# A change to a kernel

A Trainium2 kernel in raw Bass. Each change is traced through the code before it is run; then its result is given, and at the end why.

## The inputs

The reference program's inputs, by name, type and shape:

~~~text
L0_attn_x: float32 [2, 1024, 512]
L0_attn_log_decay: float32 [16]
L0_attn_Wq: float32 [512, 512]
L0_attn_Wk: float32 [512, 512]
L0_attn_Wv: float32 [512, 512]
L0_attn_Wo: float32 [512, 512]
L0_attn_Wg1: float32 [512, 32]
L0_attn_Wg2: float32 [32, 512]
L0_attn_norm_w: float32 [512]
L0_ffn_W1: float32 [2048, 512]
L0_ffn_W2: float32 [512, 2048]
L0_ffn_W3: float32 [2048, 512]
L1_attn_z: float32 [4, 512, 512]
L1_attn_W_bc: float32 [128, 512]
L1_attn_W_dt: float32 [512, 64]
L1_attn_b_dt: float32 [512]
L1_attn_A_log: float32 [512, 32]
L1_attn_D_param: float32 [512]
L1_ffn_w_gate_up: float32 [4096, 512]
L1_ffn_w_down: float32 [512, 2048]
~~~

## The kernel

This version passes the check below. Parts that the changes do not touch are left out, as marked.

~~~python
from contextlib import ExitStack
import concourse.bass as bass
from concourse import mybir
F32 = mybir.dt.float32
F32R = mybir.dt.float32r
BF16 = mybir.dt.bfloat16
I32 = mybir.dt.int32
ALU = mybir.AluOpType
ACT = mybir.ActivationFunctionType
P = 128
D = 512
KD = D // P
# ... lines 13 to 15 left out
NT = TOK // TT
# ... lines 17 to 76 left out
def attention_phase(nc, joint, w13a, en, cn, w13b, w13x, x_dram, aw_d, ld_tok, ld_feat, ld_cols, wg1_d, wg2_d, nw_d, w2n, w2h):
    with ExitStack() as ctx:
# ... lines 79 to 118 left out
        s_x = [p.sem(f"x_in{t}") for t in range(NT)]
# ... lines 120 to 149 left out
        ITEMS = sum(PER_ROUND, [])
# ... lines 151 to 153 left out
        def by_dve(items):
            return sum(n in ("kT", "wo", "mb") for n in items)
# ... lines 156 to 158 left out
        class Round:
            def __init__(self, t):
                self.t, self.prev, self.items = t, t - 1, PER_ROUND[t]
                self.first, self.tail, self.norms_x = t == 0, t == NT, self.items is NEXT
                self.base = sum(len(items) for items in PER_ROUND[:t])
# ... lines 164 to 182 left out
        with nc.Block() as block:
            @block.sync
            def _(sp):
                def load_x(t):
                    sp.dma_start(x[:, :, t * TT:(t + 1) * TT], x_dram[:, :, t * TT:(t + 1) * TT]).then_inc(s_x[t], 16)
# ... lines 188 to 433 left out
            def _(act):
# ... lines 435 to 452 left out
                def body(rd):
# ... lines 454 to 576 left out
                    else:
                        for i in range(1, NT):
                            act.wait_ge(s_x[i], 16)
# ... lines 580 to 704 left out
                        low_of_normed()
                    if rd.norms_x:
                        dve.wait_ge(s_ln, KD * (t - 1))
                    for c in range(CPT):
                        dve.wait_ge(s_pj, rd.done("kT", c))
                        dve.tensor_tensor(kd[:, c, :], rd.bank("kT", c), kdec[:, :], ALU.mult)\
                           .then_inc(s_dt, 1)
                    dve.wait_ge(*rd.out("gate", KD - 1))
                    dve.wait_ge(s_st, (CPT + 1) * t + 1)
                    for c in range(CPT):
                        n = CPT * t + c
                        for j in range(HPT):
                            dve.wait_ge(s_sc, HPT * n + j + 1)
                            dve.tensor_tensor(pr[:, j], scores[j], dmask[:, j], ALU.mult).then_inc(s_pr, 1)
                        dve.wait_ge(s_u, n + 1)
                        for m in range(KD):
                            mm = dve.scalar_tensor_tensor(out=st[:, m], in0=st[:, m], scalar=cdec[:, m:m + 1],
                                                          in1=u_ps[:, m], op0=ALU.mult, op1=ALU.add)
                        mm.then_inc(s_st, 1)
                        if not rd.first:
                            add_outputs(WO_BESIDE[c])
                        dve.wait_ge(s_o, n + 1)
                        gated = sig[:, :, c * CH:(c + 1) * CH]
                        dve.scalar_tensor_tensor(out=gated, in0=gated, scalar=1.0, in1=o_ps[:, :, :],
                                                 op0=ALU.add, op1=ALU.mult).then_inc(s_og, 1)
                        dve.wait_ge(s_st, n + t + 2)
                for rd in ROUNDS:
                    body(rd)
QD = P // NS
QB = 32 // QD
JB = P // 32
SPO = JB * QB
NO = NT * KD
STEPS = NO * SPO
AHEAD = 3
SMOOTH = 3
PIECES = 6 * HC
PER_PASS = UNITS * PIECES
CHUNKS = 2 * NT * NC
LAST_UNIT = 2 * NT * UNITS - 1
FIRST_TICK = -24
SCAN_TICK, SCAN_SPAN = 118, 536
LAST_TICK = 2 * NT * PER_PASS + 24
ALONE = (UNITS, LAST_UNIT + 1)
DOWN_PIECES = [(m, part) for m in range(KD) for part in range(HC // 2)]
PIECE_AT, GATE_END, UP_END, DOWN_END = {}, {}, {}, {}
def put(tick, kind, unit, which):
    PIECE_AT[tick] = kind, unit, which
    if kind == "down":
        if which[1] == HC // 2 - 1:
            DOWN_END[unit, which[0]] = tick
    elif which % 4 == 1:
        GATE_END[HC * unit + which // 4] = tick
    elif which % 4 == 3:
        UP_END[HC * unit + which // 4] = tick
for u_ in range(LAST_UNIT + 2):
    t_ = PIECES * u_
    if u_ in ALONE:
        down_at_ = list(range(2 * KD))
        order_ = sorted(DOWN_PIECES, key=lambda d: d[1])
    else:
        down_at_ = [4 * m + 2 + part for m, part in DOWN_PIECES]
        order_ = DOWN_PIECES
    if u_:
        for pos_, d_ in zip(down_at_, order_):
            put(t_ + pos_, "down", u_ - 1, d_)
    if u_ <= LAST_UNIT:
        for i_, pos_ in enumerate(pos for pos in range(PIECES) if pos not in down_at_):
            put(t_ + pos_, "gate_up", u_, i_)
ADD_TICK = {key: tick + (key[0] + 1 not in ALONE) for key, tick in DOWN_END.items()}
ADD_AT = {tick: key for key, tick in ADD_TICK.items()}
NORM_TILE = (2, 3, 0, 1, 0, 2, 3, 1, 0, 2, 1, 3, 2, 3)
NORM_SCRATCH = (1, 1, 0, 1, 1, 0, 1, 1, 0, 0, 1, 1, 0, 0)
PASSES_BEFORE_NORM = (0, 0, 1, 2, 2, 3, 4, 4, 5, 5, 6, 6, 7, 7)
NORM_WIDE = (2, 2, 2, 2, 1, 2, 2, 1, 1, 1, 1, 2, 2, 2)
NORM_BEFORE_FFN = (None, None, 0, 1, 4, 7, 9, 11)
NORM_AFTER_SCAN = NORM_BEFORE_FFN[NT:]
NORM_BEFORE_SCAN = (2, 3, 5, 6)
NORM_AT_END = (8, 10, 12, 13)
AT_ONCE = (NORM_BEFORE_SCAN[0], NORM_AT_END[-1])
# ... lines 785 to 795 stand in the diff
STATES_TICK = ((113, 114), (233, 235), (330, 332), (426, 428))
SOFT_TICK = ((108, (0,)), (114, (1, 2, 3)))
LOG_TICK = (None, 230, 331, 427)
PARTS_TICK = ((109, 123, 132, 141), (231, 240, 249, 258), (332, 342, 352, 362), (428, 436, 443, 450))
PARTS_STEPS = (0, 1, 2, 1, 3, 4, 5, 7)
PARTS_STEPS_FIRST = (0, 0, 0, 0, 0, 0, 0, 1)
PRE_TICK = (34, 58, 66, 74, 82) + tuple(126 + 22 * i for i in range(NC - 5))
def silu_stays(tick):
    return tick < SILU_UNTIL or tick >= SILU_FROM
def at_tick(ticks):
    return {tick: i for i, tick in enumerate(ticks)}
def at_tick_by_m(ticks, step=None):
    return {tick + (0 if step is None else (PARTS_STEPS if t or m else PARTS_STEPS_FIRST)[step]): (t, m)
            for t, row in enumerate(ticks) for m, tick in enumerate(row)}
def stretch(start, width):
    return [start + k // width for k in range(KD)]
MEAN_PARTS_AT = {tick: e for e, tick in MEAN_PARTS_TICK.items()}
MEAN_AT = {tick: e for e, tick in MEAN_TICK.items()}
VAR_PARTS_AT, VAR_AT = at_tick(VAR_PARTS_TICK), at_tick(VAR_TICK)
CENTRE_AT, SQUARE_AT, SCALE_AT, FIRST_SQUARE = {}, {}, {}, {}
for e_, w_ in enumerate(NORM_WIDE):
# ... lines 817 to 823 stand in the diff
    for k_, tick_ in enumerate(squares_):
        SQUARE_AT.setdefault(tick_, []).append((e_, k_))
    for k_, tick_ in enumerate([VAR_TICK[e_]] * KD if e_ in AT_ONCE else stretch(VAR_TICK[e_] + 1, w_)):
        SCALE_AT.setdefault(tick_, []).append((e_, k_))
SCALE_TICK_END = {e: VAR_TICK[e] if e in AT_ONCE else VAR_TICK[e] + 1 + (KD - 1) // w for e, w in enumerate(NORM_WIDE)}
SPLIT_AT = {b_ + k_: (p_, k_) for p_, b_ in enumerate(SPLIT_TICK) if p_ for k_ in range(KD)}
RANK_AT = at_tick(RANK_TICK)
RANK_COPY_AT = {tick + (t > 0): t for t, tick in enumerate(RANK_TICK)}
DT_AT = at_tick_by_m(DT_TICK)
STATES_AT = at_tick_by_m(STATES_TICK)
SIZE_AT, INPUT_AT, HIGH_AT, DELTA_STORE_AT, REST_AT, MID_AT, LOW_AT, PARTS_STORE_AT = (
    at_tick_by_m(PARTS_TICK, step) for step in range(8))
SOFT_AT = {tick: (0, ms) for tick, ms in SOFT_TICK}
EXP_AT = {tick if t_ or ms == (0,) else DT_TICK[0][KD - 1]: (t_, ms) for tick, (t_, ms) in SOFT_AT.items()}
EXP_AT.update({tick + 1: (t_, (m_,)) for tick, (t_, m_) in DT_AT.items() if t_})
LOG_AT = {LOG_TICK[t_] + min(m_, 2): (t_, (2, 3) if m_ == 2 else (m_,)) for t_ in range(1, NT) for m_ in range(KD - 1)}
NORM_IN_SCAN = [e for e, tick in enumerate(VAR_TICK) if SCAN_TICK <= tick < SCAN_TICK + SCAN_SPAN - 1]
PRE_AT = at_tick(PRE_TICK)
SILU_AT, HIDDEN_AT, H_SPLIT_AT = ({tick + n: idx for idx, tick in ends.items()}
                                  for ends, n in ((GATE_END, 1), (UP_END, 1), (UP_END, 2)))
W13_HIGH_AT = {UP_END[idx - 2] + 1: idx for idx in range(2, NC)}
RAW13_AT = {tick + 2: idx + 2 for tick, idx in W13_HIGH_AT.items() if idx + 2 < NC}
W2_HIGH_AT = {PIECES * u + tick: HC * u + c for u in range(UNITS) for c, tick in enumerate((1, 4, 9, 12) if u else (3, 9, 13, 18))}
RAW2_AT = {tick + 2: idx + 2 for tick, idx in W2_HIGH_AT.items() if idx + 2 < NC}
W13_STORE_AT = {tick + 3: idx for tick, idx in W13_HIGH_AT.items()}
W13_LOAD_AT = {}
W2_LOAD_AT = {}
for idx_ in range(NC, CHUNKS):
    for branch_, ends_ in enumerate((GATE_END, UP_END)):
        W13_LOAD_AT.setdefault(ends_[idx_ - 2] + 1, []).append((idx_, branch_))
for u_ in range(UNITS, LAST_UNIT + 1):
    for m_ in range(KD):
        W2_LOAD_AT.setdefault(DOWN_END[u_ - 1 - (u_ == UNITS), m_] + 1, []).append((u_, m_))
PARTS_BEFORE_NORM = [sum(low < FIRST_SQUARE[e] for low in LOW_AT) for e in range(len(NORM_TILE))]
def bank_of(name, key):
    if name == "down":
        return key[1] if key[0] + 1 in ALONE else 0
    return 3 if name in ("mean_parts", "mean", "var_parts", "var") and key == NORM_AFTER_SCAN[-1] else 0
TURN, TURNS = {}, [0, 0, 0, 0]
for tick_ in range(FIRST_TICK, LAST_TICK):
    for name_, at_ in (("mean_parts", MEAN_PARTS_AT), ("mean", MEAN_AT), ("var_parts", VAR_PARTS_AT), ("var", VAR_AT), ("rank", RANK_AT), ("states", STATES_AT), ("dt", DT_AT)):
        if tick_ in at_:
            b_ = bank_of(name_, at_[tick_])
            TURN[name_, at_[tick_]] = TURNS[b_]
            TURNS[b_] += 1
    if tick_ in ADD_AT:
        b_ = bank_of("down", ADD_AT[tick_])
        TURN["down", ADD_AT[tick_]] = TURNS[b_]
        TURNS[b_] += 1
SHARED_BANK_AT = (MEAN_PARTS_AT, MEAN_AT, VAR_PARTS_AT, VAR_AT, STATES_AT, DT_AT, RANK_AT, RANK_AT, RANK_AT)
OTHER_WORK = [sum(tick in at for at in SHARED_BANK_AT) for tick in range(SCAN_TICK + SCAN_SPAN + SMOOTH)]
STEP_SHARE = [1 + sum(OTHER_WORK[tick - SMOOTH:tick + SMOOTH + 1]) / (2 * SMOOTH + 1)
              for tick in range(SCAN_TICK, SCAN_TICK + SCAN_SPAN) for half in range(2)]
STEP_AT = {}
def place_steps():
    scale, reached, s = STEPS / sum(STEP_SHARE), 0.0, 0
    for i, share in enumerate(STEP_SHARE):
        if reached >= s and s < STEPS:
            STEP_AT[SCAN_TICK + i // 2, i % 2] = s
            s += 1
        reached += share * scale
    assert s == STEPS
place_steps()
NO_STEP = -10 ** 6
def step_at(tick, half):
    if SCAN_TICK <= tick < SCAN_TICK + SCAN_SPAN:
        return STEP_AT.get((tick, half), NO_STEP)
    if half:
        return NO_STEP
    return tick - SCAN_TICK if tick < SCAN_TICK else tick - SCAN_TICK - SCAN_SPAN + STEPS
def tile_of(o):
    return o // KD
def place(s):
    o, q = divmod(s, SPO)
    return o, q // JB, q % JB
def column(s):
    o, q = divmod(s, SPO)
    return (o % KD) * SPO + q
def carried(s):
    return tile_of(s // SPO) % TILES_PER_SEQ > 0
def keeps(s):
    return tile_of(s // SPO) % TILES_PER_SEQ < TILES_PER_SEQ - 1
def pairs_kept(s):
    return sum(keeps(2 * i) for i in range(s // 2 + 1))
def trunk_phase(nc, joint, w13a, w2a, w13x, w2b, sel_d, ysel_d, bsel_d, wall_d, wdt_d, fp_d, al_d, out):
# ... lines 909 to 913 left out
    with ExitStack() as ctx:
# ... lines 915 to 965 left out
        s_m, s_c, s_q, s_v, s_r, s_x, s_out = (p.sem(f"norm_{n}") for n in (
            "mean", "centred", "squares", "var", "rstd", "x", "out"))
        s_xh, s_xl = joint.xh, joint.xl
        s_mp, s_vp = p.sem("norm_mean_parts"), p.sem("norm_var_parts")
# ... lines 970 to 991 left out
        with nc.Block() as block:
            @block.sync
            def _(sp):
# ... lines 995 to 1072 left out
                def tile_out(e):
                    t = NORM_TILE[e]
                    for k in range(KD):
                        sp.wait_ge(s_x, KD * e + k + 1)
                        sp.dma_start(out[:, k, tok(t)], x[:, k, tok(t)]).then_inc(s_out, 16)
                constants()
                for tick in range(FIRST_TICK, LAST_TICK):
# ... lines 1080 to 1093 left out
                    for idx, branch in W13_LOAD_AT.get(tick, ()):
                        w13_load(idx, branch)
                    for unit, m in W2_LOAD_AT.get(tick, ()):
# ... lines 1097 to 1118 left out
            def _(pe):
# ... lines 1120 to 1164 left out
                def mean_parts(e):
# ... lines 1166 to 1174 left out
                    mm.then_inc(s_mp, 1)
# ... lines 1176 to 1188 left out
                def rank_of(t, half):
# ... lines 1190 to 1192 left out
                    for k in range(2 * half, 2 * half + 2):
                        pe.wait_ge(s_x, KD * NORM_BEFORE_SCAN[t] + k + 1)
# ... lines 1195 to 1218 left out
                        dt_of(*DT_AT[tick])
                def spread_inputs(pair):
                    s = 2 * pair
                    o, r, first = place(s)
                    if s % SPO == 0:
                        pe.wait_ge(s_ld[o % 2], 16 * 3 * JB * (o // 2 + 1))
                    if s >= NU:
                        pe.wait_ge(s_hs, s - NU + 2)
                    for j in (first, first + 1):
                        rows = slice(j * 32, j * 32 + 3 * 2 * QD)
                        mm = pe.matmul(uu[:, j], sel[rows, r % 2, :], stk[rows, o % 2, r // 2], tile_position=(j * 32, 0))
                    mm.then_inc(s_uu, 1)
                def sum_states(quad):
                    s = JB * quad
                    o, r, _ = place(s)
                    pe.wait_ge(s_hc, s + JB)
                    if r == 0 and o >= 1:
                        pe.wait_ge(s_yo, o)
                    for j in range(JB):
                        mm = pe.matmul(yb[j * 32:(j + 1) * 32, :], ysel[:, 32 - QD * (r + 1):64 - QD * (r + 1)], hc[(s + j) % NC_],
                                       start=(r == 0), stop=(r == QB - 1), skip_group_check=True,
                                       tile_position=(0, j * 32))
                    mm.then_inc(s_ys, 1)
                for tick in range(FIRST_TICK, LAST_TICK):
                    for half in range(2):
                        s = step_at(tick, half)
                        if s >= -1 and s % 2 == 1 and s + 1 < STEPS:
                            spread_inputs((s + 1) // 2)
                        if s >= LAG and (s - LAG) % JB == JB - 1 and s - LAG < STEPS:
                            sum_states((s - LAG) // JB)
                        bank_turn(tick, half)
                        ffn(tick, half)
            @block.scalar
            def _(act):
                def a_neg():
                    act.wait_ge(s_const, 112)
                    act.preload_act_table_set(LOG_EXP)
                    act.activation(a[:, :], a[:, :], ACT.Exp).then_inc(s_a, 1)
                    act.preload_act_table_set(SILU)
                    act.wait_ge(s_a, 1)
                    act.mul(a[:, :], a[:, :], -1.0).then_inc(s_a, 1)
                def w13_high(idx):
                    act.wait_ge(s_raw13[idx % 2], 16 * (idx // 2 + 1))
                    if idx >= W13:
                        act.wait_ge(s_u, idx - W13 + 1)
                        act.wait_ge(s_st13[idx % W13], 16 * (idx // W13))
                    act.copy(w13[idx % W13][:, :, 0], raw13[idx % 2]).then_inc(s_hi13, 1)
                def w2_high(idx):
                    act.wait_ge(s_raw2[idx % 2], 16 * (idx // 2 + 1))
                    raw, mean_of_row = raw2[idx % 2].rearrange("p (m t) -> p m t", m=KD), wmean[:, idx % 2:idx % 2 + 1]
                    unit, c = divmod(idx, HC)
                    if unit >= 2:
                        act.wait_ge(s_y, KD * (unit - 1))
                        act.wait_ge(s_st2[unit - 2], 16 * HC)
                    act.activation(w2_of(unit)[:, :, c, 0], raw, ACT.Copy, scale=-1.0 / D, accum_out=mean_of_row)\
                       .then_inc(s_wm, 1)
                    act.wait_ge(s_wm, idx + 1)
                    act.activation(raw, raw, ACT.Identity, bias=mean_of_row).then_inc(s_wc, 1)
                    act.wait_ge(s_wc, idx + 1)
                    act.copy(w2_of(unit)[:, :, c, 0], raw).then_inc(s_hi2, 1)
                def pre_centre(i):
                    act.wait_ge(s_bl, 16 * i + 16)
                    if i:
                        act.wait_ge(s_bs, 16 * i)
                    act.activation(pre_hl[:, :, 0], pre_raw, ACT.Copy, scale=-1.0 / D, accum_out=wmean[:, 2:3]).then_inc(s_bm, 1)
                    act.wait_ge(s_bm, i + 1)
                    act.activation(pre[:, 0], pre[:, 0], ACT.Identity, bias=wmean[:, 2:3]).then_inc(s_bc2, 1)
                def pre_high(i):
                    act.wait_ge(s_bc2, i + 1)
                    act.copy(pre_hl[:, :, 0].bitcast(F32R), pre_raw).then_inc(s_bh, 1)
                def silu(idx, alone):
                    if not alone:
                        act.preload_act_table_set(SILU)
                    act.wait_ge(s_g, idx + 1)
                    if idx >= RH:
                        act.wait_ge(s_y, KD * ((idx - RH) // HC + 1))
                    act.activation(sg[:, idx % RH], gate[:, :], ACT.Silu).then_inc(s_sg, 1)
                    if not alone:
                        act.preload_act_table_set(LOG_EXP)
                def h_high(idx):
# ... lines 1299 to 1307 stand in the diff
                    act.copy(mean[:, :], bank_for("mean", e)).then_inc(s_bank[bank_of("mean", e)], 1)
                def var_parts(e):
                    act.wait_ge(s_vp, e + 1)
                    if e:
                        act.wait_ge(s_x, KD * e)
                    act.mul(rstd[:, :], bank_for("var_parts", e), HD / D).then_inc(s_bank[bank_of("var_parts", e)], 1)
                def inverse_root(e, between_silus):
                    if between_silus:
                        act.preload_act_table_set(LOG_EXP)
                    act.wait_ge(s_v, e + 1)
                    act.activation(rstd[:, :], bank_for("var", e), ACT.Ln, bias=eps).then_inc(s_bank[bank_of("var", e)], 1)
                    act.wait_ge(*taken("var", e))
                    act.activation(rstd[:, :], rstd[:, :], ACT.Exp, scale=-0.5).then_inc(s_r, 1)
                    if between_silus:
                        act.preload_act_table_set(SILU)
                def square(e, k):
                    if e in ZERO_MEAN:
                        act.wait_ge(*taken("down", (PASS_BEFORE[e] * UNITS + UNITS - 1, k)))
                    else:
                        act.wait_ge(s_c, KD * WITH_MEAN.index(e) + k + 1)
                    if k == 0 and e:
                        act.wait_ge(s_v, e)
                        act.wait_ge(s_u, NC * PASSES_BEFORE_NORM[e])
                        act.wait_ge(s_p3, PARTS_BEFORE_NORM[e])
                    act.activation(squares_of(e)[:, k], x[:, k, tok(NORM_TILE[e])], ACT.Square).then_inc(s_q, 1)
                def x_high(f, k):
                    if f >= 2:
                        act.wait_ge(s_x, KD * NORM_BEFORE_FFN[f] + k + 1)
                    if f >= 2 and k == 0:
                        act.wait_ge(s_u, NC * (f - 1))
                        if f < 2 + NT:
                            act.wait_ge(s_p3, KD * (f - 1))
                            act.wait_ge(s_ds, 16 * KD * (f - 1))
# ... lines 1341 to 1346 stand in the diff
                    if t >= 2:
                        act.wait_ge(s_hc, KD * SPO * (t - 1))
                    act.copy((brep, crep)[i][:, t % 2], bank[:, :]).then_inc(s_bank[0], 1)
                def dt_take(t, m):
                    act.wait_ge(s_dt, KD * t + m + 1)
                    if m == 0:
                        act.wait_ge(s_u, NC * (t + 1))
                    act.activation(soft_of(t)[:, m], bank[:, :], ACT.Abs, bias=bdt[:, m:m + 1]).then_inc(s_ab, 1)
                    act.activation(delta_of(t)[:, m], bank[:, :], ACT.Relu, bias=bdt[:, m:m + 1]).then_inc(s_bank[0], 1)
                def soft_exp(t, ms):
                    n, part = KD * t + ms[-1] + 1, soft_of(t)[:, ms[0]:ms[-1] + 1]
                    act.wait_ge(s_ab, n)
                    act.activation(part, part, ACT.Exp, scale=-1.0).then_inc(s_ex, len(ms))
                def soft_log(t, ms):
                    n, part = KD * t + ms[-1] + 1, soft_of(t)[:, ms[0]:ms[-1] + 1]
                    act.wait_ge(s_ex, n)
                    act.activation(part, part, ACT.Ln, bias=1.0).then_inc(s_so, len(ms))
                def log_only(t, ms):
                    n, part = KD * t + ms[-1] + 1, soft_of(t)[:, ms[0]:ms[-1] + 1]
                    act.wait_ge(s_ex, n)
                    act.activation(part, part, ACT.Ln, bias=1.0).then_inc(s_so, len(ms))
                def part_high(t, m):
                    n = KD * t + m
                    act.wait_ge(s_du, n + 1)
                    if n:
                        act.wait_ge(s_wr, 16 * n)
                    act.copy(parts[:, 0], soft_of(t)[:, m]).then_inc(s_p0, 1)
                def part_mid(t, m):
                    act.wait_ge(s_p1, KD * t + m + 1)
                    act.copy(parts[:, 1], soft_of(t)[:, m]).then_inc(s_p2, 1)
                def decay(s):
                    pair = s // 2
                    if s % 2 == 0:
                        act.wait_ge(s_dr[pair % (NR // 2)], 16 * (pair // (NR // 2) + 1))
                    if s >= ND:
                        act.wait_ge(s_hs, s - ND + 1)
                    act.activation(da[:, s % ND], dring[:, s % NR], ACT.Exp,
                                   scale=a[:, column(s):column(s) + 1]).then_inc(s_da, 1)
                def carry(s):
                    act.wait_ge(s_hs, s + 2)
                    act.copy(last[:, column(s):column(s) + 2], hs[:, s % NH:s % NH + 2, TT - 1]).then_inc(s_ca, 1)
                act.preload_act_table_set(SILU)
                for tick in range(FIRST_TICK, LAST_TICK):
                    steps = step_at(tick, 0), step_at(tick, 1)
                    if tick > FIRST_TICK and silu_stays(tick) != silu_stays(tick - 1):
                        act.preload_act_table_set(SILU if silu_stays(tick) else LOG_EXP)
                    if tick in W13_HIGH_AT:
                        w13_high(W13_HIGH_AT[tick])
                    for s in steps:
                        if s == -1:
                            for first in range(AHEAD):
                                decay(first)
                        if 0 <= s and s + AHEAD < STEPS:
                            decay(s + AHEAD)
                        if s == -1:
                            states_copy(0, 1)
                    if tick in MEAN_PARTS_AT:
                        mean_parts(MEAN_PARTS_AT[tick])
                    if tick in MEAN_AT:
                        mean_copy(MEAN_AT[tick])
                    if tick in VAR_PARTS_AT:
                        var_parts(VAR_PARTS_AT[tick])
                    if tick in VAR_AT:
                        inverse_root(VAR_AT[tick], silu_stays(tick))
                    if tick in RANK_COPY_AT:
                        rank_copy(RANK_COPY_AT[tick])
                    if tick in STATES_AT and STATES_AT[tick] != (0, 1):
                        states_copy(*STATES_AT[tick])
                    if tick == PARTS_TICK[0][0]:
                        part_high(0, 0)
                    if tick in DT_AT:
                        dt_take(*DT_AT[tick])
                    if tick == PARTS_TICK[0][0]:
                        part_mid(0, 0)
                    if tick in SILU_AT and SILU_AT[tick]:
                        silu(SILU_AT[tick], silu_stays(tick))
                    if tick in H_SPLIT_AT:
                        h_high(H_SPLIT_AT[tick])
                    for s in steps:
                        if s >= 4 and s % 2 == 0 and s - 4 < STEPS and keeps(s - 4):
                            carry(s - 4)
                    for e, k in SQUARE_AT.get(tick, ()):
# ... lines 1429 to 1450 left out
            def _(dve):
# ... lines 1452 to 1460 left out
                def centre(e, k):
# ... lines 1462 to 1464 left out
                    dve.tensor_tensor(xt, xt, mean[:, :], ALU.subtract).then_inc(s_c, 1)
                def scale(e, k):
# ... lines 1467 to 1469 left out
                    dve.tensor_tensor(xt, xt, rstd[:, :], ALU.mult).then_inc(s_x, 1)
# ... lines 1471 to 1516 left out
                for tick in range(FIRST_TICK, LAST_TICK):
# ... lines 1518 to 1523 left out
                    for e, k in CENTRE_AT.get(tick, ()):
                        if e not in NORM_IN_SCAN:
                            centre(e, k)
                    for e, k in SCALE_AT.get(tick, ()):
# ... lines 1528 to 1537 left out
            def _(pool):
# ... lines 1539 to 1567 left out
                def centre(e, k):
# ... lines 1569 to 1571 left out
                    pool.tensor_tensor(xt, xt, mean[:, :], ALU.subtract).then_inc(s_c, 1)
                def scale(e, k):
# ... lines 1574 to 1576 left out
                    pool.tensor_tensor(xt, xt, rstd[:, :], ALU.mult).then_inc(s_x, 1)
# ... lines 1578 to 1594 left out
                for tick in range(FIRST_TICK, LAST_TICK):
# ... lines 1596 to 1602 left out
                    for e, k in CENTRE_AT.get(tick, ()):
                        if e in NORM_IN_SCAN:
                            centre(e, k)
                    for e, k in SCALE_AT.get(tick, ()):
# ... lines 1607 to 1707 left out
~~~

## The check

Each version is built for the chip and then run in the instruction-level simulator with its race detector on. The run must end, and the outputs must be finite and agree with the reference within bounds. A version can fail by a data race, a semaphore race, a deadlock, NaN or inf, wrong values, a read of memory that it has not written, or a refusal by the build. The simulator fills memory that was never written with NaN and refuses most reads of bytes that still belong to an earlier tile. The race detector takes semaphore waits and drains, with what follows from them, as order. Queue order serves between TensorE's matmuls and transposes, except in the row-tile case below; on another engine it does not order a compute instruction's write after an earlier compute instruction's read, whatever the distance. It also counts as data races, when nothing orders them, two engines on one PSUM bank and 32-partition quadrant, reads included; two matmuls from different row tiles of one tiling mode into one bank and quadrant; and two Pool instructions in which different Q7 cores both read or both write the same 16 partitions, the cores being counted from each operand's start partition. A wait on an engine's compute instruction covers its earlier compute instructions. Most reads of SBUF or PSUM bytes last written under another tensor's name are refused, padding included.

## Change 1, to the kernel above

~~~diff
--- before.py
+++ after.py
@@ -785,11 +785,12 @@
 ZERO_MEAN = NORM_BEFORE_SCAN + NORM_AT_END
 WITH_MEAN = [e for e in range(len(NORM_TILE)) if e not in ZERO_MEAN]
 PASS_BEFORE = {e: p for es, first in ((NORM_BEFORE_SCAN, 0), (NORM_AT_END, NT)) for p, e in enumerate(es, first)}
-MEAN_PARTS_TICK = {0: 8, 1: 41, 4: 269, 7: 449, 9: 537, 11: 660}
-MEAN_TICK = {0: 11, 1: 43, 4: 273, 7: 453, 9: 541, 11: 660}
+MEAN_PARTS_TICK = {0: 8, 1: 41, 4: 269, 7: 393, 9: 537, 11: 660}
+MEAN_TICK = {0: 11, 1: 43, 4: 273, 7: 397, 9: 541, 11: 660}
+SQUARES_TICK = {7: 456}
 VAR_PARTS_TICK = (16, 48, 105, 210, 281, 306, 402, 461, 498, 549, 594, 663, 690, 777)
 VAR_TICK = (19, 53, 105, 212, 283, 308, 404, 465, 500, 551, 596, 663, 692, 777)
-SPLIT_TICK = (FIRST_TICK, 84, 163, 282, 374, 469, 556, 665)
+SPLIT_TICK = (FIRST_TICK, 84, 163, 282, 374, 472, 562, 665)
 RANK_TICK = (106, 215, 312, 408)
 DT_TICK = ((107, 109, 111, 112), (216, 221, 225, 229), (317, 321, 325, 329), (413, 417, 421, 425))
 SILU_UNTIL, SILU_FROM = VAR_TICK[NORM_BEFORE_SCAN[0]], SCAN_TICK + SCAN_SPAN
@@ -817,7 +818,7 @@
     if e_ in ZERO_MEAN:
         squares_ = [ADD_TICK[PASS_BEFORE[e_] * UNITS + UNITS - 1, k] + 1 for k in range(KD)]
     else:
-        squares_ = stretch(MEAN_TICK[e_] + 3 - w_ + (w_ == 1), w_)
+        squares_ = stretch(SQUARES_TICK.get(e_, MEAN_TICK[e_] + 3 - w_ + (w_ == 1)), w_)
         for k_, tick_ in enumerate(stretch(MEAN_TICK[e_] + 1, w_)):
             CENTRE_AT.setdefault(tick_, []).append((e_, k_))
     FIRST_SQUARE[e_] = squares_[0]
@@ -1299,9 +1300,10 @@
                     act.wait_ge(s_h, idx + 1)
                     act.copy(hh[:, idx % RH], sg[:, idx % RH]).then_inc(s_hh, 1)
                 def mean_parts(e):
-                    act.wait_ge(s_mp, WITH_MEAN.index(e) + 1)
-                    if e:
-                        act.wait_ge(s_x, KD * e)
+                    n = WITH_MEAN.index(e)
+                    act.wait_ge(s_mp, n + 1)
+                    if n:
+                        act.wait_ge(s_c, KD * n)
                     act.mul(mean[:, :], bank_for("mean_parts", e), HD / D).then_inc(s_bank[bank_of("mean_parts", e)], 1)
                 def mean_copy(e):
                     act.wait_ge(s_m, WITH_MEAN.index(e) + 1)
@@ -1341,6 +1343,7 @@
                     act.copy(xh[:, f % 2, k], x[:, k, tok(f % NT)]).then_inc(s_xh, 1)
                 def rank_copy(t):
                     act.wait_ge(s_rm, t + 1)
+                    act.wait_ge(s_c, KD * sum(MEAN_TICK[e] < RANK_TICK[t] for e in WITH_MEAN))
                     act.copy(rbc[:, :], bank[:, :]).then_inc(s_bank[0], 1)
                 def states_copy(t, i):
                     act.wait_ge(s_bc, 2 * t + i + 1)
~~~

### Trace

1. The diff in order.
- `MEAN_PARTS_TICK[7]` goes 449 to 393 and `MEAN_TICK[7]` 453 to 397. This touches `mean`, bank 0, `s_mp`, `s_m`, `s_bank[0]`, `s_c`, x of tile `NORM_TILE[7] = 1`, the `TURN` table and `STEP_AT`.
- `SQUARES_TICK = {7: 456}` is new and feeds `squares_`, hence `SQUARE_AT` and `FIRST_SQUARE`.
- `SPLIT_TICK` goes 469 to 472 (f = 5) and 556 to 562 (f = 6), touching `xh` and `s_xh`.
- ACT `mean_parts` replaces the wait `s_x >= KD*e` by `s_c >= KD*n`.
- ACT `rank_copy` gains a wait on `s_c` before it writes `rbc`.

2. Constants. The `W2_HIGH_AT` tuples have four entries per unit, so HC = 4 and PIECES = 24. KD is 4. The ticks near 777 fit UNITS = 4, NC = 16 and a pass of 96 ticks. NORM_BEFORE_SCAN and NORM_AT_END give WITH_MEAN = 0, 1, 4, 7, 9, 11.

3. Squares. The old expression gave 453 + 3 - 1 + 1 = 456, and NORM_WIDE[7] = 1, so k runs at 456..459 in both versions. `FIRST_SQUARE[7]` and `PARTS_BEFORE_NORM[7]` do not move. The centres move from 454..457 to 398..401. `square(7, k)` waits for `s_c >= 12 + k + 1`, which still names centre(7, k).

4. Is `mean` overwritten while still read? Its users under that name are `mean_parts` (ACT write), the PE mean matmul, `mean_copy` (ACT write) and `centre`. For e = 7, n = 3, the wait is `s_c >= 12`: four centres each of e = 0, 1 and 4. `mean_copy` of the earlier norm had already waited for `s_m`, so the PE read is over too. For e = 1 the wait is 4, for e = 9 it is 16, for e = 11 it is 20. Every earlier reader is covered.

5. What else did the dropped `s_x` wait protect? `rstd` belongs to `var_parts`, which keeps `act.wait_ge(s_x, KD * e)`. Norm 6 runs var_parts at 402 and the inverse root at 404, between centre(7) and var_parts(7) at 461. It writes `rstd`, not `mean`. With the old wait of 28, tick 393 would have blocked on scale(6), which needs ACT's tick 404; the new wait removes that cycle.

6. Can several increments meet the new waits? DVE centres e = 0, 1, 11 and Pool centres 4, 7, 9, because NORM_IN_SCAN depends on VAR_TICK, which is unchanged. Each batch of centres needs its own `mean_copy`, issued after the ACT wait for the previous batch. At the wait for 12, increment 13 cannot exist. The same holds for 4, 8, 16 and 20.

7. `rank_copy`. The sums for RANK_TICK 106, 215, 312, 408 over MEAN_TICK 11, 43, 273, 397, 541, 660 are 2, 2, 3, 4, so the waits are 8, 8, 12, 16. ACT reaches them at ticks 106, 216, 313, 409. The centres asked for sit at or before 401, and their mean copies come earlier on ACT. No wait points forward. The next increments (9, 13, 17) need mean copies later on ACT's queue, so no foreign increment meets them.

8. Suppose `rbc` shares bytes with `mean`; its declaration is left out. Then mean_parts(7) at 393 must follow the PE reads of `rbc` for t = 2. ACT took `s_dt` through 12 in `dt_take(2, 3)` at 329, and states_copy at 332 waited for `s_bc`. In the other direction, rank_copy(3) waits for centre(7) by `s_c >= 16`. Both directions close.

9. Bank 0 turns. Unit 15's down sums have ADD_TICK 388, 392, 396, 400. The new entries are 393 and 397, each one tick after an add, as 269 and 273 stand to 268 and 272. `TURN` is rebuilt from the ticks, and PE and ACT both walk ticks upward. ACT's squares for norm 6 at 389, 393, 397, 401 wait only for earlier down adds. No two turns change places between engines.

10. Is tile 1 through the scan when PE reaches 393? PE's `mean_parts` must wait for the tile's outputs, though that wait is in left-out lines. If it outran `sum_states` on the same queue, it would deadlock. The step table settles most of it. The sum of STEP_SHARE is 1072 + 2*49 = 1170. Up to tick 393 it has reached 550 + 52 + 0.9, about 603, which is 0.515 of the total. With 1024 steps that is step 527 or 528; tile 1 ends at 511, so the distance is 16.

11. One step per half tick caps this, so a backlog must be checked. Events at 306..332 push 88 units into 66 slots: 77 steps wanted, a backlog of 11. The recovery is 0.125 per slot, 88 slots or 44 ticks, so it clears near 380. Step 10 stands at 393.

12. How much distance is needed? LAG is not printed. Norm 11 has its mean parts at 660, where `step_at` gives STEPS + 6, while tile 3's last step is STEPS - 1. The kernel before the change passes with a distance of 7, so LAG and the following output work fit in 7. Sixteen exceeds that; with STEPS = 512 the figure would be about 8, still enough.

13. Moving two events shifts steps between 390 and 456 earlier by at most 4 units, 3.5 steps. Those lie in tile 2, whose parts were made from 332 to about 369. Tile 3 starts near tick 513, after the tables agree again. The backlog after 431 is about 12 and drains before tile 2's end is needed at 537. Both events stay inside the scan, so the total share is the same; `assert s == STEPS` checks that every step is placed.

14. Early centring of x tile 1. The down adds in these ticks go to tile 3 and then to tile 0, and the scan is in tile 2. The pieces printed for tile 1 (parts, rank) finished long before. PE's own read of tile 1 for the mean precedes the centre through `s_mp` and `s_m`.

15. Pool now runs centre(7) at 398..401 before scale(6) from 405. `s_c` and `s_x` are separate counts, so norm 6 still adds 25..28 and norm 7 adds 29..32. Centre(7) depends on PE and ACT at 397 or before; nothing printed there asks for Pool's later scale(6).

16. Splits. f = 5 writes `xh` at 472..475, after scale(7) at 466..469 and before pass 5 at 480. f = 6 writes at 562..565, after scale(9) at 552..555 and before pass 6 at 576. The waits `s_u >= 64` and `s_u >= 80` refer to passes finished by 384 and 480. `s_p3 >= 16` and `s_ds >= 256` refer to parts finished around 455. Both moves are later, with slack before the reader.

17. Weighing. No operand, dtype or space changes. The riskiest new access is the ACT write of `mean` at tick 393, closed by `act.wait_ge(s_c, KD * n)`, with its twin, the write of `rbc` at 409, closed by `s_c >= 16`. The remaining doubt is a wait in the left-out lines of PE's `mean_parts` or Pool's `centre` that would ask for norm 6's scale. The printed lines support a pass.

Verdict before the run: it passes the check (chance of passing: 84 in 100).

### Result

The version passed the check. It also gave the right result on a Trainium2 chip.

## Why change 1 passed

A near version deadlocked:

~~~text
DeadlockException: Deadlock detected!
simulate(): machine quiescent with 10 timeline(s) still parked — deadlock:
  Core 0: PE waits for ACT, ACT waits for PE.
  Core 0: PE is stuck at I-9171 (EventSemaphore, just before kernel.py:74): bank_taken0 (Sem186) is 99 and must be >= 100. ACT I-14594 (TensorCopy, kernel.py:1310) would add 1, but ACT is stuck at it; 86 more instructions would add to it.
  Core 0: ACT is stuck at I-14594 (TensorCopy, kernel.py:1310): norm_mean (Sem212) is 3 and must be >= 4. PE I-9196 (Matmult, kernel.py:1179) would add 1, but comes 21 instructions after I-9171, where PE is stuck; 2 more instructions would add to it.
[cut]
~~~

From that version to this one:

~~~diff
--- before.py
+++ after.py
@@ -787,5 +787,5 @@
 PASS_BEFORE = {e: p for es, first in ((NORM_BEFORE_SCAN, 0), (NORM_AT_END, NT)) for p, e in enumerate(es, first)}
 MEAN_PARTS_TICK = {0: 8, 1: 41, 4: 269, 7: 393, 9: 537, 11: 660}
-MEAN_TICK = {0: 11, 1: 43, 4: 273, 7: 396, 9: 541, 11: 660}
+MEAN_TICK = {0: 11, 1: 43, 4: 273, 7: 397, 9: 541, 11: 660}
 SQUARES_TICK = {7: 456}
 VAR_PARTS_TICK = (16, 48, 105, 210, 281, 306, 402, 461, 498, 549, 594, 663, 690, 777)
~~~

The easiest place to break is the order in bank 0. The `TURN` loop numbers `mean_parts` and `mean` at their own tick, but a down group only at its add tick and after the other kinds, while PE's pieces stand earlier in `PIECE_AT`.

Unit 15's pieces are at ticks 386/387, 390/391, 394/395 and 398/399, with adds at 388, 392, 396 and 400. With `MEAN_TICK` 7 at 396, the mean gets its turn before the down group added at 396, yet PE meets that group at 394, before the mean matmul. The message fits. PE is stuck on `bank_taken0`, 99 against 100. The missing increment is ACT's `TensorCopy`, the `act.copy` of `mean_copy`, which needs `norm_mean` 4. PE's matmul for it comes 21 instructions after the stuck wait. That the stuck wait guards the down group of m = 2 is likely; the message does not name it.

The line `7: 397` puts the mean after that add and before the pieces at 398. The mean parts at 393 likewise stand between add 392 and piece 394. The rule, that turn order must equal PE's issue order, comes from the code and the message.

On `mean` itself, `act.wait_ge(s_c, KD * n)` asks for 12 and keeps the earlier centres' reads ahead of the write.

The trace in hindsight. The forecast was right. Step 9 decided it, though its reason is too weak: tables "rebuilt from the ticks" and ticks walked upward hold for 396 as well, which deadlocks. It gave the adds but never compared the piece ticks 394 and 398.

Step 9 is also false in saying that norm 6's squares "wait only for earlier down adds": for k = 0 the code also waits for `s_v` 6, `s_u` 64 and `s_p3` 12. ACT asked for `s_v` 6 at tick 308 and for `s_p3` 12 at tick 374. It did not ask for `s_u` 64 earlier, but the last up piece of that pass is at tick 383, before the down pieces at 386, so nothing follows.

Steps 4 to 7 close the `mean` and `rbc` waits with right counts. Step 8 supposed shared bytes; steps 10 to 13 guessed STEPS and inferred LAG. Steps 14 and 15 lean on left-out waits. The pass settles that no such wait deadlocks, not the guessed figures.

To carry over. When a tick is moved in a schedule whose turns on a shared PSUM bank are numbered from a table, compare it with the tick at which PE starts each multi-piece group, since a group numbered at its add tick leaves no legal slot between its first piece and that tick.
